# A change to a kernel

A Trainium2 kernel in raw Bass. Each change is traced through the code before it is run; then its result is given, and at the end why.

## The inputs

From the reference program:

~~~python
kernel_name = 'mk_gnn_preln_d4_gnn_r32_743ca8'
~~~

The reference program's inputs, by name, type and shape:

~~~text
x: float32 [625, 512]
src: int32 [20000]
dst: int32 [20000]
edge_type_10: int32 [20000]
edge_weight: float32 [20000]
node_vec1: float32 [625, 1]
L0_gnn_W1: float32 [512, 512]
L0_gnn_b1: float32 [512]
L0_gnn_W2: float32 [512, 512]
L0_gnn_b2: float32 [512]
L1_gnn_W1: float32 [512, 64]
L1_gnn_b1: float32 [64]
L1_gnn_W2: float32 [64, 512]
L1_gnn_b2: float32 [512]
L2_gnn_f_w1: float32 [64, 16]
L2_gnn_f_b1: float32 [16]
L2_gnn_f_w2: float32 [16, 16]
L2_gnn_f_b2: float32 [16]
L2_gnn_s1_w: float32 [4, 16, 512]
L2_gnn_s1_b: float32 [4, 512]
L2_gnn_b1_w: float32 [4, 16, 512]
L2_gnn_b1_b: float32 [4, 512]
L2_gnn_wq: float32 [4, 512, 512]
L2_gnn_bq: float32 [4, 512]
L2_gnn_wk: float32 [4, 512, 512]
L2_gnn_bk: float32 [4, 512]
L2_gnn_wv: float32 [4, 512, 512]
L2_gnn_bv: float32 [4, 512]
L2_gnn_wo: float32 [4, 512, 512]
L2_gnn_bo: float32 [4, 512]
L2_gnn_s2_w: float32 [4, 16, 512]
L2_gnn_s2_b: float32 [4, 512]
L2_gnn_b2_w: float32 [4, 16, 512]
L2_gnn_b2_b: float32 [4, 512]
L2_gnn_m_w1: float32 [4, 512, 512]
L2_gnn_m_b1: float32 [4, 512]
L2_gnn_m_w2: float32 [4, 512, 512]
L2_gnn_m_b2: float32 [4, 512]
L3_gnn_Wq: float32 [2, 512, 512]
L3_gnn_bq: float32 [2, 512]
L3_gnn_Wk: float32 [2, 512, 512]
L3_gnn_bk: float32 [2, 512]
L3_gnn_Wv: float32 [2, 512, 512]
L3_gnn_bv: float32 [2, 512]
L3_gnn_Ws: float32 [2, 512, 512]
L3_gnn_bs: float32 [2, 512]
L3_gnn_W1: float32 [512, 1024]
L3_gnn_b1: float32 [1024]
L3_gnn_W2: float32 [1024, 512]
L3_gnn_b2: float32 [512]
L3_gnn_ln_g: float32 [512]
L3_gnn_ln_b: float32 [512]
~~~

## The kernel

This version passes the check below. Parts that the changes do not touch are left out, as marked.

~~~python
from contextlib import ExitStack
import concourse.bass as bass
import numpy as np
from concourse import mybir
FP32, F32R = mybir.dt.float32, mybir.dt.float32r
BF16, FP16, I32 = mybir.dt.bfloat16, mybir.dt.float16, mybir.dt.int32
ALU = mybir.AluOpType
ACT = mybir.ActivationFunctionType
N, D, E = 625, 512, 20000
TILES, R = 5, 125
C = D // 128
H2 = 314
W = 2 * H2
SLOTS = 4
PASSES = ((0, 0), (0, 1), (1, 0))
NOEDGE = -1.0e30
EPS = 1e-5
BLOCKS, HEADS2 = 4, 4
LAYERS, HEADS3 = 2, 8
SCALE2, SCALE3 = float(np.sqrt(D // HEADS2)), float(np.sqrt(D // HEADS3))
HID = 64
RING_P = 5
SMALL_RING = 8
COND = 16
ET = E // R
# ... lines 26 to 32 stand in the diff
        self.at, self.uses = {}, [0] * SLOTS
        for i, n in enumerate(names):
            if n != "-":
                assert n not in self.at, n
                self.at[n] = (i % SLOTS, self.uses[i % SLOTS])
                self.uses[i % SLOTS] += 1
        self.before = list(counts)
        counts[:] = [b + times * n for b, n in zip(counts, self.uses)]
    def count(self, name, it):
        s, k = self.at[name]
        return it * self.uses[s] + (self.before[s] + k)
# ... lines 44 to 55 left out
    def __init__(self, sem, per_body=0):
        self.sem, self.per_body, self.n, self.it = sem, per_body, 0, 0
# ... lines 58 to 60 left out
    def done(self, ins):
        ins.then_inc(self.sem, 1)
        self.n += 1
# ... lines 64 to 99 left out
spo0 scale:s0_0 ws2 scale:s0_1 spo1 scale:s0_2 spo2 scale:s0_3 scale:s0_4 row1:0 scale:s1_0 row1:1 scale:s1_1
row1:2 row1:3 scale:s1_2 scale:s1_3 row1:4 scale:s1_4 scale:s2_0 scale:s2_1 scale:s2_2 scale:s2_3 spp0
scale:s2_4 spf0 spp1 scale:s3_0 scale:s3_1 scale:s3_2 scale:s3_3 scale:s3_4 spo3 rstd:n2_0 spf1 spp2 rstd:n2_1
# ... lines 103 to 137 left out
spw0 spw1 scale:s0_0 scale:s0_1 spw2 scale:s0_2 spw3 scale:s0_3 scale:s0_4 scale:s1_0 scale:s1_1 scale:s1_2
scale:s1_3 scale:s1_4 scale:s2_0 scale:s2_1 scale:s2_2 scale:s2_3 scale:s2_4 scale:s3_0 scale:s3_1 scale:s3_2
scale:s3_3 scale:s3_4 scale:s4_0 scale:s4_1 scale:s4_2 scale:s4_3 scale:s4_4 spq0 spq1 scale:s5_0 scale:s5_1
scale:s5_2 scale:s5_3 spk0 spk1 scale:s5_4 scale:s6_0 spv0 spv1 scale:s6_1 scale:s6_2 scale:s6_3 scale:s6_4
scale:s7_0 scale:s7_1 scale:s7_2 scale:s7_3 scale:s7_4 spv2 spv3 spq2 spq3 spk2 spk3
# ... lines 143 to 149 left out
def build(nc, a, out):
    sizes = dict(res=10240, mask=12576, w0=16384, w1=16384, w2=16384, yt=20480, qk=20096, v=20480,
                 p=12576, pt=25120, ot=20096, ws=8192, cond=2528, rows=6144, small=4096)
# ... lines 153 to 157 left out
    def sb(name, region, shape, dtype=FP32, skip=0):
        return nc.alloc_sbuf_tensor_at(name, shape, dtype, offset=at[region] + skip, align_bytes=16)
# ... lines 160 to 169 left out
    def wide(s, p0=0, p1=128):
        return ps[s][p0:p1, :].rearrange("p (a b) -> p a b", a=2)[:, :, 0:H2]
# ... lines 172 to 180 left out
    ident = small("ident", [128, 128])
# ... lines 182 to 201 left out
    vtmp = sb("vtmp", "ot", [R, 2, D])
# ... lines 203 to 209 left out
    pt = pair("pt", "pt", [R, TILES, W])
    ot = pair("ot", "ot", [128, C, W])
# ... lines 212 to 215 left out
    def sem(name):
        return nc.alloc_semaphore(name)
# ... lines 218 to 222 left out
    def matmul3(pe, out_ap, lhs, rhs, count, ready=None):
        for kk in range(count):
# ... lines 225 to 228 left out
            for n, (i, j) in enumerate(PASSES):
# ... lines 230 to 232 left out
    def pe_wide(pe, jobs, name, it, lhs, rhs, count, m=128, ready=None, parts=(0, 1)):
        s = jobs.acquire(pe, name, it) if 0 in parts else jobs.at[name][0]
        for half in parts:
            ins = matmul3(pe, ps[s][0:m, 512 * half:512 * half + H2], lhs,
                          lambda j, kk: rhs(j, kk)[:, H2 * half:H2 * half + H2], count, None if half else ready)
# ... lines 238 to 242 left out
    def pe_transposes(pe, jobs, name, it, source, count, rows_in, rows_out):
        s = jobs.acquire(pe, name, it)
        for b in range(count):
            ins = pe.transpose(ps[s][0:rows_out, 128 * b:128 * b + rows_in], source(b),
                               ident[0:rows_in, 0:rows_in])
        ins.then_inc(jobs.filled[s], 1)
    def t_slice(t):
        return slice(t * R, (t + 1) * R)
    def proj(weights, act):
        return (lambda c: (lambda i, kk: weights[i][:, kk, c * 128:(c + 1) * 128])), (lambda j, kk: act[j][:, kk, :])
    def split_weights(pool, steps, slot, split_sem, pieces=range(C), cols=D):
        for kk in pieces:
            own(pool)
            steps.done(pool.tensor_scalar(w[slot][0][:, kk, 0:cols], w_raw[slot][:, kk, 0:cols], 1.0, 1.0,
                                          ALU.mult, ALU.mult))
# ... lines 258 to 265 left out
    def pool_rstd(pool, steps, t, rstd_done):
        own(pool)
        steps.done(pool.tensor_scalar(rstd[:, t:t + 1], mv[:, t, 1:2], EPS, 1.0, ALU.add, ALU.mult))
# ... lines 269 to 272 left out
        pool.tensor_scalar(nmr[:, t:t + 1], mv[:, t, 0:1], rstd[:, t:t + 1], -1.0, ALU.mult,
                           ALU.mult).then_inc(rstd_done, 1)
    def act_hi(act, jobs, name, it, out_ap, in_ap, hi_done, bias=0.0):
        jobs.wait_filled(act, name, it)
        act.activation(out_ap, in_ap, ACT.Identity, bias=bias).then_inc(hi_done, 1)
    def pe_scores(pe, jobs, h, t, it, qs, ks, r0, r1):
        pe_wide(pe, jobs, f"s{h}_{t}", it, lambda i, kk: qs[i][r0:r1, t_slice(t)], lambda j, kk: ks[j][r0:r1, :], 1, R)
# ... lines 280 to 283 left out
    def pe_values(pe, jobs, h, c, it, parts=(0, 1), order=()):
        for part in parts:
# ... lines 286 to 289 left out
            pe_wide(pe, jobs, f"pv{h}", it, lambda i, kk: v[i][:, kk, c * 128:(c + 1) * 128],
                    lambda j, kk: pt[j][:, kk, :], TILES, parts=(part,))
    def dve_scores(dve, jobs, u, it, scale):
# ... lines 293 to 296 left out
        dve.tensor_tensor_reduce(out=halves(prob[:, u % RING_P, :]), in0=wide(s, 0, R),
                                 in1=halves(mask[:, u % TILES, :]), scale=-scale, scalar=1e20, op0=ALU.add,
                                 op1=ALU.min, accum_out=low[:, o:o + 1]).then_inc(jobs.drained[s], 1)
    def act_exp(act, jobs, u, it, exp_done):
        jobs.wait_drained(act, f"s{u // TILES}_{u % TILES}", it)
        o = u % SMALL_RING
        act.activation(prob[:, u % RING_P, :], prob[:, u % RING_P, :], ACT.Exp, bias=low[:, o:o + 1], scale=-1.0,
                       accum_out=denom[:, o:o + 1]).then_inc(exp_done, 1)
    def dve_inverse(dve, steps, u, it, units, exp_done, rinv_done):
        dve.wait_ge(exp_done, it * units + u + 1)
        o = u % SMALL_RING
        steps.done(dve.tensor_scalar(rinv[:, o:o + 1], denom[:, o:o + 1], 1e-16, None, ALU.add))
        steps.wait(dve)
        dve.reciprocal(rinv[:, o:o + 1], rinv[:, o:o + 1]).then_inc(rinv_done, 1)
    def pool_inverse(pool, steps, u, ready):
# ... lines 312 to 314 left out
        steps.done(pool.tensor_scalar(rinv[:, o:o + 1], denom[:, o:o + 1], 1e-16, 1.0, ALU.add, ALU.mult))
        steps.wait(pool)
        steps.done(pool.tensor_tensor(rinv[:, o:o + 1], rinv[:, o:o + 1], neg_one[:, :], ALU.pow))
    def pool_scale(pool, u, it, units, rinv_done, scaled, count=None):
# ... lines 319 to 321 left out
        pool.tensor_scalar(prob[:, u % RING_P, :], prob[:, u % RING_P, :], rinv[:, o:o + 1], 1.0, ALU.mult,
                           ALU.mult).then_inc(scaled, 1)
    def pt_view(part, t):
        return pt[part][:, :, t_slice(t)]
    cnt = sb("cnt", "p", [R, TILES, W])
    cnt_i = cnt[:].bitcast(I32)
    ids = [sb(n, "rows", [R, ET], I32, skip) for n, skip in (("dst_i", 0), ("src_i", 640))]
    dstf = sb("dstf", "rows", [R, ET], FP32, 1280)
    srcf = sb("srcf", "rows", [R, ET], FP32, 1920)
    srcm = sb("srcm", "rows", [R, ET], FP32, 2560)
    srcv = sb("srcv", "rows", [R, ET], FP32, 3200)
    upper = sb("upper", "rows", [R, ET], FP32, 3840)
    node = sb("node", "qk", [R, W], FP16)
    OH = 8
# ... lines 336 to 348 stand in the diff
    s_ids, s_x, s_node, s_idf = sem("ids_loaded"), sem("x_loaded"), sem("node_made"), sem("ids_ready")
# ... lines 350 to 356 stand in the diff
    s_st, s_rs, s_hn, s_hh, s_hl = sem("a_stats"), sem("a_rstd"), sem("a_norm"), sem("a_hhi"), sem("a_hlo")
    s_pa, s_va = sem("a_pool_steps"), sem("a_dve_steps")
    s_ws0 = [sem(f"l0_w{n}_split") for n in range(3)]
    def column(dst, src):
        return dst, src
    with nc.Block() as block:
        @block.sync
        def _(sp):
            sp.dma_start(ids[0][:], a["dst"].rearrange("(p t) -> p t", t=ET)).then_inc(s_ids, 16)
            sp.dma_start(ids[1][:], a["src"].rearrange("(p t) -> p t", t=ET)).then_inc(s_ids, 16)
            sp.dma_start(x[:], a["x"].rearrange("(t p) f -> p t f", p=R)).then_inc(s_x, 16)
            sp.wait_ge(s_x, 16)
            for n, name in enumerate(("L0_gnn_W1", "L0_gnn_W2")):
                sp.dma_start(w_raw[n][:], a[name].rearrange("(c p) n -> p c n", p=128)).then_inc(s_wl[n], 16)
            with nc.allow_non_contiguous_dma("bias columns"):
# ... lines 372 to 374 left out
                    src = a[name] if pat == 1 else a[name].rearrange("b n -> (b n)")
                    sp.dma_start(dst[:], src.rearrange("(c p) -> p c", p=128)).then_inc(s_small, 16)
            sp.wait_ge(s_small, 8 * 16)
        @block.gpsimd
        def _(pool):
            steps = Steps(s_pa)
            pool.iota(node[:], [[1, W]], base=0, channel_multiplier=0,
                      allow_small_or_imprecise_dtypes=True).then_inc(s_node, 1)
            steps.done(pool.memset(ident[:], 0.0))
            steps.done(pool.memset(cnt[:], 0.0))
            steps.wait(pool)
# ... lines 386 to 405 stand in the diff
                pool.wait_ge(s_st, t + 1)
                pool_rstd(pool, steps, t, s_rs)
            for c in range(CHUNKS):
                add(c)
                if c < 2:
                    pool.wait_ge(s_wl[c], 16)
                    split_weights(pool, steps, c, s_ws0[c])
        @block.vector
        def _(dve):
            steps = Steps(s_va)
# ... lines 416 to 419 left out
            steps.done(dve.tensor_scalar(upper[:], srcf[:], float(H2), None, ALU.is_ge))
            steps.wait(dve)
            dve.tensor_scalar(srcv[:], upper[:], PACK - 1, 1.0, ALU.mult, ALU.add).then_inc(s_idf, 1)
            dve.scalar_tensor_tensor(out=srcm[:], in0=upper[:], scalar=-float(H2), in1=srcf[:], op0=ALU.mult,
                                     op1=ALU.add).then_inc(s_idf, 1)
            dve.wait_ge(s_idf, 3)
            dve.tensor_scalar(nsrcm[:], srcm[:], -1.0, None, ALU.mult).then_inc(s_idf, 1)
            dve.tensor_scalar(nsrcv[:], srcv[:], -1.0, None, ALU.mult).then_inc(s_idf, 1)
            dve.wait_ge(s_node, 1)
            def onehots(tile, o, first):
                if not first:
                    dve.wait_ge(s_ohu, tile - OH + 1)
                dve.tensor_scalar(oh_d[:, o, :], node[:], dstf[:, bass.ds(tile, 1)], None,
                                  ALU.is_equal).then_inc(s_oh, 1)
                if o not in OHA:
                    dve.tensor_scalar(oh_s[:, o, :], node[:, 0:H2], srcm[:, bass.ds(tile, 1)],
# ... lines 436 to 459 stand in the diff
                if c == 1:
                    for t in range(TILES):
                        dve.wait_ge(s_hh, t + 1)
                        dve.tensor_tensor(h_pair[1][:, t, :], res[:, t, :], h_pair[0][:, t, :].bitcast(FP32),
                                          ALU.subtract).then_inc(s_hl, 1)
            for m in range(TILES + 1):
                if m < TILES:
# ... lines 467 to 473 stand in the diff
            act.wait_ge(s_idf, 5)
            act.wait_ge(s_node, 1)
            def move(c):
                for m in range(TILES):
# ... lines 478 to 487 stand in the diff
                    act.activation(away[:, n, :], node[:, 0:H2], ACT.Abs,
                                   bias=nsrcm[:, bass.ds(tile, 1)]).then_inc(s_away, 1)
                    act.wait_ge(s_away, nth + 1)
                    if not first:
                        act.wait_ge(s_ohu, tile - OH + 1)
# ... lines 493 to 501 stand in the diff
                    for t in range(TILES):
                        act.wait_ge(s_rs, t + 1)
                        act.activation(res[:, t, :], x[:, t, :], ACT.Relu, bias=nmr[:, t:t + 1],
                                       scale=rstd[:, t:t + 1]).then_inc(s_hn, 1)
                        act.wait_ge(s_hn, t + 1)
                        act.activation(h_pair[0][:, t, :], res[:, t, :], ACT.Copy).then_inc(s_hh, 1)
                    onehots(c, 3)
                else:
                    with act.Fori(2, CT // OH) as j:
                        onehots(c, j)
            move(CHUNKS - 1)
            for m in range(TILES):
                act.wait_ge(s_last, m + 1)
                act.activation(cnt[:, m, H2:W], cnt_i[:, m, H2:W], ACT.Copy).then_inc(s_float, 1)
        @block.tensor
        def _(pe):
            before = [sum(1 if p in OHA else 2 for p in range(o + 1)) for o in range(OH)]
            by_act = [sum(p in OHA for p in range(o + 1)) for o in range(OH)]
            GROUPS = CT // OH
            def ready(c, j, o):
                pe.wait_ge(s_oh, j * before[-1] + (c * GROUPS * before[-1] + before[o]))
                if by_act[o]:
                    pe.wait_ge(s_oha, j * by_act[-1] + (c * GROUPS * by_act[-1] + by_act[o]))
            def count(c, o, m, start=False, stop=False):
                return pe.matmul(bank((c * TILES + m) % 8), oh_d[:, o, t_slice(m)], oh_s[:, o, :], start=start, stop=stop)
            def edge_tile(c, j, o, stop=False):
                ready(c, j, o)
                for m in range(TILES):
                    ins = count(c, o, m, stop=stop)
                ins.then_inc(s_ohu, 1)
            for c in range(CHUNKS):
                FREE = range(3) if c else range(TILES)
                for o in range(2):
                    ready(c, 0, o)
# ... lines 536 to 542 stand in the diff
                ins.then_inc(s_ohu, 2)
                for o in range(2, OH):
                    edge_tile(c, 0, o)
                with pe.Fori(1, GROUPS - 1) as j:
                    for o in range(OH):
                        edge_tile(c, j, o)
                if c < CHUNKS - 1:
                    for o in range(OH):
                        edge_tile(c, GROUPS - 1, o, o == OH - 1)
                    pe.wait_ge(s_ohu, (c + 1) * CT)
                    pe.sem_inc(s_cf, TILES)
                else:
                    for m in range(TILES):
# ... lines 556 to 559 left out
                        ins.then_inc(s_cf, 1)
    bi = pair("bi", "pt", [R, TILES, W])
    ai_hi = sb("ai_hi", "ot", [R, TILES, W], F32R)
    ai_lo = sb("ai_lo", "ot", [R, 3, W], F32R, TILES * W * 4)
# ... lines 564 to 571 left out
    r_sum = sb("r_sum", "pt", [R, TILES, HID], FP32, 8 * W * 4)
# ... lines 573 to 581 left out
    noise = sb("noise", "pt", [64, W])
    phase = sb("phase", "pt", [64, W], FP32, W * 4)
    turns = sb("turns", "pt", [64, W], I32, 2 * W * 4)
    angle = sb("angle", "pt", [64, W], FP32, 3 * W * 4)
    emb = sb("emb", "pt", [64, W], FP32, 4 * W * 4)
    pre = sb("pre", "pt", [COND, W], FP32, 5 * W * 4)
    sig = sb("sig", "pt", [COND, W], FP32, 6 * W * 4)
    CONST = 8 * W * 4 + TILES * HID * 4
    act1 = sb("act1", "pt", [32, W], FP32, CONST)
    f_w1 = sb("f_w1", "pt", [64, COND], FP32, CONST + W * 4)
    f_w2 = sb("f_w2", "pt", [COND + 1, 128], FP32, CONST + W * 4 + 64)
    f_b1 = sb("f_b1", "pt", [COND, 1], FP32, CONST + W * 4 + 592)
    freq = sb("freq", "pt", [64, 1], FP32, CONST + W * 4 + 624)
    quarter = sb("quarter", "pt", [64, 1], FP32, CONST + W * 4 + 656)
    shift = sb("shift", "pt", [64, 1], FP32, CONST + W * 4 + 688)
# ... lines 597 to 621 left out
    def load_ws(sp, which, it):
        for quad in range(4):
            for n, kind in enumerate("sb"):
                sp.dma_start(ws_raw[32 * quad:32 * quad + COND, n, :],
                             block_of(f"L2_gnn_{kind}{which}_w", it).rearrange("a c n -> (a c) n")).then_inc(s_wsl, 16)
                sp.dma_start(ws_raw[32 * quad + COND:32 * quad + COND + 1, n, :],
                             block_of(f"L2_gnn_{kind}{which}_b", it)).then_inc(s_wsl, 16)
    WS_DMAS = 16
    def split_ws(pool, steps):
        own(pool)
        steps.done(pool.tensor_scalar(ws[:], ws_raw[:], 1.0, 1.0, ALU.mult, ALU.mult))
# ... lines 633 to 638 left out
    with nc.Block() as block:
        @block.sync
        def _(sp):
# ... lines 642 to 669 left out
            sp.dma_start(mask_spill, cnt[:]).then_inc(s_sp, 16)
# ... lines 671 to 677 left out
        def _(pool):
# ... lines 679 to 686 left out
            for t in range(TILES):
                steps.done(pool.tensor_scalar(ai(0, t), cnt[:, t, :], 1.0, 1.0, ALU.mult, ALU.mult))
                steps.wait(pool)
                pool.tensor_tensor(ai(1, t), cnt[:, t, :], ai(0, t).bitcast(FP32),
                                   ALU.subtract).then_inc(s_ai, 1)
            pool.wait_ge(s_row, 16)
            for t in range(TILES):
                pool.tensor_tensor(x[:, t, :], x[:, t, :], b2row[:], ALU.add).then_inc(s_xb, 1)
            pool.wait_ge(s_wl[2], 48)
            steps.done(pool.tensor_scalar(w_l1[1][:, 0:W2COL + D], w_l1[0][:, 0:W2COL + D], 1.0, 1.0, ALU.mult,
                                          ALU.mult))
# ... lines 698 to 715 left out
            pool.tensor_scalar(freq[:], freq[:], float(np.float32(2 * np.pi / 16)), 1.0, ALU.mult,
                               ALU.mult).then_inc(s_k, 1)
# ... lines 718 to 736 left out
            for part in pt:
# ... lines 738 to 740 left out
        def _(act):
# ... lines 742 to 745 left out
            for t in range(TILES):
                s = jobs.wait_filled(act, f"b{t}")
                act.activation(mask[:, t, 0:N].rearrange("p (a b) -> p a b", a=TILES), blocks(s, TILES, R),
                               ACT.Copy).then_inc(s_hn, 1)
                act.activation(bi[0][:, t, 0:N].rearrange("p (a b) -> p a b", a=TILES), blocks(s, TILES, R),
                               ACT.Copy).then_inc(s_hi, 1)
# ... lines 752 to 756 left out
            for c in range(C):
# ... lines 758 to 760 left out
                act.activation(halves(rtmp[:, c % 2, :]), wide(s), ACT.Relu,
                               bias=b0c[:, c:c + 1]).then_inc(jobs.drained[s], 1)
# ... lines 763 to 767 left out
            act.activation(halves(pre[:]), wide(s, 0, COND), ACT.Identity, bias=f_b1[:, 0:1]).then_inc(jobs.drained[s], 1)
            jobs.wait_drained(act, "c1")
            act.activation(sig[:], pre[:], ACT.Exp, scale=-1.0).then_inc(s_ex, 1)
            for t in range(TILES + 1):
                if t < TILES:
                    act.wait_ge(s_rs, t + 1)
                    act.activation(res[:, t, :], x[:, t, :], ACT.Relu, bias=nmr[:, t:t + 1],
                                   scale=rstd[:, t:t + 1]).then_inc(s_hn, 1)
                if t > 0:
                    s = jobs.at[f"y{t - 1}"][0]
                    act_hi(act, jobs, f"y{t - 1}", 0, ht1[0][:, :, t_slice(t - 1)], blocks(s, C), s_hi)
# ... lines 779 to 781 left out
            act.activation(halves(cond[:]), wide(s), ACT.Copy).then_inc(s_c2, 1)
            for t in range(TILES):
                act.wait_ge(s_rs, TILES + t + 1)
                act.activation(res[:, t, :], x[:, t, :], ACT.Relu, bias=nmr[:, t:t + 1],
                               scale=rstd[:, t:t + 1]).then_inc(s_hn, 1)
        @block.vector
        def _(dve):
# ... lines 789 to 796 left out
            def make_mask(n):
                counts, over, t = (mask, SCALE2, n) if n < TILES else (cnt, SCALE3, n - TILES)
# ... lines 799 to 802 left out
                diagonal = counts[:, t, t_slice(t)]
                steps.done(dve.tensor_tensor(diagonal, diagonal, ident[0:R, 0:R], ALU.subtract))
# ... lines 805 to 809 left out
                steps.done(dve.tensor_scalar(counts[:, t, :], counts[:, t, :], 0.0, NOEDGE, ALU.is_equal, ALU.mult))
                steps.wait(dve)
                dve.wait_ge(s_ln, n + 1)
                dve.scalar_tensor_tensor(out=counts[:, t, :], in0=scratch[:], scalar=over, in1=counts[:, t, :],
                                         op0=ALU.mult, op1=ALU.add).then_inc(s_m, 1)
            def embed_noise():
                dve.wait_ge(s_in, 48)
                dve.wait_ge(s_k, 4)
                steps.done(dve.tensor_scalar(phase[:], noise[:], freq[:, 0:1], None, ALU.mult))
                steps.wait(dve)
                steps.done(dve.tensor_scalar(turns[:], phase[:], float(1 / (2 * np.pi)), quarter[:, 0:1], ALU.mult,
                                             ALU.add))
                steps.wait(dve)
                steps.done(dve.scalar_tensor_tensor(out=angle[:], in0=turns[:], scalar=-TWO_PI_HIGH, in1=phase[:],
                                                    op0=ALU.mult, op1=ALU.add))
                steps.wait(dve)
                steps.done(dve.scalar_tensor_tensor(out=phase[:], in0=turns[:], scalar=-TWO_PI_LOW, in1=angle[:],
                                                    op0=ALU.mult, op1=ALU.add))
                steps.wait(dve)
                steps.done(dve.tensor_scalar(angle[:], phase[:], shift[:, 0:1], 3.14159, ALU.add, ALU.min))
                steps.wait(dve)
                dve.tensor_scalar(phase[:], angle[:], -3.14159, None, ALU.max).then_inc(s_ang, 1)
            def act_one():
                dve.wait_ge(s_ex, 1)
                steps.done(dve.tensor_scalar(sig[:], sig[:], 1.0, None, ALU.add))
# ... lines 835 to 837 left out
                dve.tensor_tensor(act1[0:COND, :], pre[:], sig[:], ALU.mult).then_inc(s_a1, 1)
# ... lines 839 to 856 left out
            def residual(name, t):
                s = jobs.wait_filled(dve, name)
                dve.tensor_tensor(x[:, t, :], ps[s][0:R, 0:D], x[:, t, :], ALU.add).then_inc(jobs.drained[s], 1)
            def lo_y(t):
                lo(f"y{t}", ht1[1][:, :, t_slice(t)], lambda s: blocks(s, C), ht1[0][:, :, t_slice(t)])
# ... lines 862 to 872 left out
            dve.tensor_tensor(r_sum[:], ps[s][0:R, 0:TILES * HID].rearrange("p (a b) -> p a b", a=TILES),
                              b1row[:].rearrange("p (a b) -> p a b", a=1).to_broadcast([R, TILES, HID]),
                              ALU.add).then_inc(jobs.drained[s], 1)
# ... lines 876 to 897 left out
        def _(pe):
            for t in range(TILES):
                pe_transposes(pe, jobs, f"b{t}", 0, lambda b: cnt[:, b, t_slice(t)], TILES, R, R)
# ... lines 901 to 908 left out
            def condition(name):
                s = jobs.acquire(pe, name)
                for half in range(2):
                    cols = slice(half * H2, half * H2 + H2)
                    if name == "c1":
                        ins = pe.matmul(ps[s][0:COND, 512 * half:512 * half + H2], f_w1[:], emb[:, cols], start=True,
                                        stop=True)
                    else:
                        ins = pe.matmul(ps[s][:, 512 * half:512 * half + H2], f_w2[:], act1[0:COND + 1, cols],
                                        start=True, stop=True)
                ins.then_inc(jobs.filled[s], 1)
            def r_tile(t):
                jobs.wait_drained(pe, f"y{t}")
                return matmul3(pe, ps[r_slot][0:R, t * HID:(t + 1) * HID], lambda i, kk: ht1[i][:, kk, t_slice(t)],
                               lambda j, kk: w_l1[1 + j][:, kk * HID:(kk + 1) * HID], C)
            for name in tail[:-2]:
                t = int(name[1]) if name != "r" else 0
                if name[0] == "o":
                    pe_natural(pe, jobs, name, 0, lambda i, kk: ft[i][:, kk, t_slice(t)],
# ... lines 928 to 949 left out
            for t in range(TILES):
                pe_natural(pe, jobs, f"p{t}", 0, lambda i, kk: gt[i][:, t_slice(t)],
# ... lines 952 to 961 left out
    enc = sb("enc", "ot", [128, C, W])
    acc = sb("acc", "ot", [128, C, W], FP32, C * W * 4)
# ... lines 964 to 983 left out
    qd = [[sb(f"q_{p}{n}_doubled", "qk", [128, W], F32R, (2 * n + i) * W * 4) for i, p in enumerate("eo")] for n in range(2)]
    kd = [[sb(f"k_{p}{n}_both", "qk", [128, W], F32R, (4 + 2 * n + i) * W * 4) for i, p in enumerate("eo")] for n in range(2)]
    ql = [[sb(f"q_{p}{n}_low", "ws", [128, W], F32R, (2 * n + i) * W * 4) for i, p in enumerate("eo")] for n in range(2)]
    def load_row3(sp, n, src):
        sp.dma_start(rows[n][:], src).then_inc(s_row3[n], 16)
    xe = sb("xe", "pt", [R, TILES, D])
# ... lines 990 to 995 left out
    hi_index = {n: i for i, n in enumerate(hi_order)}
# ... lines 997 to 1007 left out
    def norm_count(which, it):
        return it * 2 * TILES + (which - 1) * TILES
# ... lines 1010 to 1013 left out
    def middle_sp(sp):
        for n, name in enumerate(("L2_gnn_bv", "L2_gnn_bo", "L2_gnn_m_b2")):
# ... lines 1016 to 1061 left out
    def pool_rstd_only(pool, steps, count, t):
        pool.wait_ge(s_st, count + (t + 1))
        own(pool)
        steps.done(pool.tensor_scalar(rstd[:, t:t + 1], mv[:, t, 1:2], EPS, 1.0, ALU.add, ALU.mult))
# ... lines 1066 to 1068 left out
    def middle_pool(pool):
        first = Steps(s_pm1)
        loop = Steps(s_pm, 2 * TILES + 2 * 2 + 6 * C)
        last = Steps(s_pm2)
        def weights(steps, n, it, loads, pieces=range(C)):
            pool.wait_ge(s_wl2[n], it * 32 + 16 * loads)
            split_weights(pool, steps, n, s_wsp[n], pieces)
        for t in range(TILES):
            pool_rstd_only(pool, first, norm_count(1, 0), t)
        weights(first, 1, 0, 1)
        weights(first, 2, 0, 1)
        def run(it, jobs, at, more):
            steps = loop if more else last
            steps.body(it if more else 0)
            def add_row(n, t, done):
                pool.wait_ge(s_rows[n], it * 16 + 16)
                pool.tensor_tensor(res[:, t, :], res[:, t, :], rows[n][:], ALU.add).then_inc(done, 1)
            for op in LOOP_POOL:
# ... lines 1087 to 1089 left out
                if kind == "scale":
# ... lines 1091 to 1110 left out
            else:
                pool.wait_ge(s_x, 16)
                for t in range(TILES):
                    pool.wait_ge(s_xb2, it * TILES + t + 1)
                    pool.tensor_tensor(res[:, t, :], res[:, t, :], xe[:, t, :], ALU.add).then_inc(s_xin, 1)
# ... lines 1116 to 1118 left out
                for n, (even, odd) in enumerate(ql):
# ... lines 1120 to 1134 left out
                for part in pt:
                    pool.memset(part[:, :, N:W].bitcast(FP32), 0.0).then_inc(s_ptpad, 1)
        body(pool, run)
    def add_residual(dve, jobs, at, name, t):
        s = jobs.wait_filled(dve, name, at)
        dve.tensor_tensor(res[:, t, :], ps[s][0:R, 0:D], res[:, t, :], ALU.add).then_inc(jobs.drained[s], 1)
    def scale_part(dve, jobs, at, name, t, count, s_y):
# ... lines 1142 to 1145 left out
        s_y.done(dve.scalar_tensor_tensor(out=y0[:, t % 2, :], in0=res[:, t, :], scalar=mv[:, t, 0:1], in1=ps[s][0:R, 0:D],
                                          op0=ALU.subtract, op1=ALU.mult))
    def shift_part(dve, jobs, at, name, t, count, s_y):
# ... lines 1149 to 1153 left out
        dve.scalar_tensor_tensor(out=y2[:, t % 2, :], in0=y0[:, t % 2, :], scalar=rstd[:, t:t + 1], in1=ps[s][0:R, D:2 * D],
                                 op0=ALU.mult, op1=ALU.add).then_inc(jobs.drained[s], 1)
    def norm_lo(dve, jobs, at, name, t, count):
        dve.wait_ge(s_hi, count)
        s = jobs.at[name][0]
        dve.tensor_tensor(yt[1][:, :, t_slice(t)], blocks(s, C), yt[0][:, :, t_slice(t)].bitcast(FP32),
                          ALU.subtract).then_inc(jobs.drained[s], 1)
    def e_lo(dve, t):
        dve.wait_ge(s_eh, t + 1)
        s = last_jobs.at[f"e{t}"][0]
        dve.tensor_tensor(yt[1][:, :, t_slice(t)], blocks(s, C), yt[0][:, :, t_slice(t)].bitcast(FP32),
                          ALU.subtract).then_inc(last_jobs.drained[s], 1)
    def v_bias3(dve, jobs, layer, t):
# ... lines 1167 to 1170 left out
        dve.tensor_tensor(xn[:, t % 2, :], ps[s][0:R, 0:D], rows[0][:], ALU.add).then_inc(jobs.drained[s], 1)
# ... lines 1172 to 1175 left out
    def v_bias(dve, jobs, at, block, t):
# ... lines 1177 to 1180 left out
        dve.tensor_tensor(vtmp[:, t % 2, :], ps[s][0:R, 0:D], rows[0][:], ALU.add).then_inc(jobs.drained[s], 1)
# ... lines 1182 to 1185 left out
    def middle_dve(dve):
        first = Steps(s_vm1)
        for t in range(TILES):
            dve_stats(dve, first, t, res[:, t, :], s_st)
        for t in range(TILES):
            scale_part(dve, first_jobs, 0, f"n1_{t}", t, norm_count(1, 0), first)
            if t > 0:
                norm_lo(dve, first_jobs, 0, f"a1_{t - 1}", t - 1, t)
            shift_part(dve, first_jobs, 0, f"n1_{t}", t, norm_count(1, 0), first)
# ... lines 1195 to 1204 left out
        last = Steps(s_vm2)
        def run(it, jobs, at, more):
            steps = loop if more else last
# ... lines 1208 to 1211 left out
            for op in LOOP_DVE:
# ... lines 1213 to 1216 left out
                if kind == "sc":
# ... lines 1218 to 1221 left out
                    dve.tensor_tensor_reduce(out=halves(prob[:, u % RING_P, :]), in0=wide(s, 0, R),
                                             in1=halves(mask[:, u % TILES, :]), scale=-1 / SCALE2, scalar=1e20,
                                             op0=ALU.add, op1=ALU.min,
# ... lines 1225 to 1231 left out
                elif kind == "lo" and name[0] in "qk":
                    s = wait_hi(name)
                    buf, bias = (q, bq2) if name[0] == "q" else (k, bk2)
                    dve.scalar_tensor_tensor(out=halves(buf[t % 2][1][:]), in0=wide(s),
                                             scalar=bias[:, bass.ds(it * C + t, 1)],
                                             in1=halves(buf[t % 2][0][:]).bitcast(FP32), op0=ALU.add,
                                             op1=ALU.subtract).then_inc(jobs.drained[s], 1)
                elif kind == "lo" and name[0] == "p":
                    s = wait_hi(name)
                    dve.tensor_tensor(halves(ot[1][:, t, :]), wide(s), halves(ot[0][:, t, :]).bitcast(FP32),
# ... lines 1242 to 1284 left out
    def v_hi3(act, jobs, layer, t):
        jobs.wait_drained(act, f"v{t}")
        act.activation(vs_hi(t), by_head(xn[:, t % 2, :]), ACT.Copy).then_inc(s_vh3, 1)
    def v_hi(act, jobs, at, block, t):
# ... lines 1289 to 1291 left out
        act.activation(v[0][:, t, :], vtmp[:, t % 2, :], ACT.Copy).then_inc(s_vh, 1)
    def middle_act(act):
        act.wait_ge(s_xs, TILES * 16)
        for name in first_norm:
            t = int(name[-1])
            s = first_jobs.at[name][0]
            if name[0] == "a":
                act_hi(act, first_jobs, name, 0, yt[0][:, :, t_slice(t)], blocks(s, C), s_hi)
            elif name[0] == "v":
                v_hi(act, first_jobs, 0, 0, t)
        def run(it, jobs, at, more):
            for op in LOOP_ACT:
# ... lines 1304 to 1307 left out
                if kind == "exp":
# ... lines 1309 to 1311 left out
                    act.activation(prob[:, u % RING_P, :], prob[:, u % RING_P, :], ACT.Exp, bias=low[:, o:o + 1],
                                   scale=-1.0, accum_out=denom[:, o:o + 1]).then_inc(s_ex, 1)
                elif kind == "relu":
                    jobs.wait_filled(act, name, at)
                    act.activation(wide(s), wide(s), ACT.Relu, bias=bm2[:, bass.ds(it * C + t, 1)]).then_inc(s_fr, 1)
                elif kind == "vh":
                    v_hi(act, jobs, at, it + 1, t)
                elif name[0] == "f":
                    act.wait_ge(s_fr, it * C + f_order.index(name) + 1)
                    act.activation(halves(ht[0][:, t, :]), wide(s), ACT.Copy).then_inc(s_fh, 1)
                elif name[0] in "qk":
                    buf, bias = (q, bq2) if name[0] == "q" else (k, bk2)
                    act_hi(act, jobs, name, at, halves(buf[t % 2][0][:]), wide(s), s_hi, bias[:, bass.ds(it * C + t, 1)])
                elif name[0] == "t":
                    act_hi(act, jobs, name, at, pt_view(0, t), blocks(s, TILES, R), s_hi)
                elif name[0] == "p":
                    act_hi(act, jobs, name, at, halves(ot[0][:, t, :]), wide(s), s_hi)
                else:
                    act_hi(act, jobs, name, at, yt[0][:, :, t_slice(t)], blocks(s, C), s_hi)
        body(act, run)
        for name in ("N0", "e0", "N1", "e1", "N2", "e2", "N3", "v0", "e3", "N4", "v1", "v2", "e4", "v3", "v4"):
            t = int(name[1])
            if name[0] == "N":
                act.wait_ge(s_rs, norm_count(1, BLOCKS) + t + 1)
                act.activation(xe[:, t, :], res[:, t, :], ACT.Relu, bias=nmr[:, t:t + 1],
                               scale=rstd[:, t:t + 1]).then_inc(s_hn, 1)
            elif name[0] == "e":
                s = last_jobs.wait_filled(act, name)
                act.activation(enc[:, :, t_slice(t)], blocks(s, C), ACT.Copy).then_inc(s_enc, 1)
                act.activation(yt[0][:, :, t_slice(t)], blocks(s, C), ACT.Copy).then_inc(s_eh, 1)
            else:
                v_hi3(act, last_jobs, 0, t)
    def middle_pe(pe):
        def weights_ready(n, block, which):
            pe.wait_ge(s_wsp[n], block * 2 * C + which * C)
        lhs_q, rhs_y = proj(w[1], yt)
        lhs_k, _ = proj(w[2], yt)
        def modulation(jobs, at, name, block):
# ... lines 1350 to 1352 left out
            for n in range(2):
                ins = pe.matmul(ps[s][0:R, D * n:D * n + D], cond[:, t_slice(t)], ws[:, n, :], start=True, stop=True)
# ... lines 1355 to 1363 left out
        def first_values(name):
# ... lines 1365 to 1368 left out
            pe_natural(pe, last_jobs, name, 0, lambda i, kk: yt[i][:, kk, t_slice(t)],
                       lambda j, kk: w[0][j][:, kk, :], C)
        def natural_piece(jobs, at, name, parts, lhs, rhs, t):
            s = jobs.acquire(pe, name, at) if 0 in parts else jobs.at[name][0]
            for kk in [*range(C - 1)] * (0 in parts) + [C - 1] * (1 in parts):
                for n, (i, j) in enumerate(PASSES):
                    ins = pe.matmul(ps[s][0:R, 0:D], lhs[i][:, kk, t_slice(t)], rhs[j][:, kk, :],
# ... lines 1376 to 1380 left out
        def v_tile(jobs, at, name, block):
# ... lines 1382 to 1385 left out
            pe_natural(pe, jobs, name, at, lambda i, kk: yt[i][:, kk, t_slice(t)],
# ... lines 1387 to 1394 left out
        def run(it, jobs, at, more):
            for name in loop_steps if more else last_steps:
# ... lines 1397 to 1430 left out
                elif kind == "o":
# ... lines 1432 to 1438 left out
                    natural_piece(jobs, at, name, parts, ot, w[0], t)
# ... lines 1440 to 1457 left out
    def layers_sp(sp):
        for it, jobs in enumerate(layer_jobs):
# ... lines 1460 to 1482 left out
    def layers_pool(pool):
        steps = Steps(s_pt)
        for it in range(LAYERS):
            for op in LAYER_POOL:
                if op[:5] == "scale":
# ... lines 1488 to 1495 left out
    def layers_dve(dve):
        steps = Steps(s_vt)
        for it, jobs in enumerate(layer_jobs):
            def wait_hi(name):
                dve.wait_ge(s_hi3, it * len(hi_order3) + hi_order3.index(name) + 1)
            for op in LAYER_DVE:
# ... lines 1502 to 1514 left out
                elif kind == "lo":
# ... lines 1516 to 1519 left out
                    if name[0] == "q":
                        high, lower, l0, bias = qd[c % 2][odd], ql[c % 2][odd], p0, bq3
                    else:
                        high, lower, l0, bias = kd[c % 2][odd], kd[c % 2][odd], 64 - p0, bk3
                    dve.scalar_tensor_tensor(out=halves(lower[l0:l0 + 64, :]), in0=wide(s, p0, p1),
                                             scalar=bias[p0:p1, b:b + 1], in1=halves(high[p0:p1, :]).bitcast(FP32),
                                             op0=ALU.add, op1=ALU.subtract).then_inc(jobs.drained[s] if odd else s_even, 1)
                elif kind == "acw":
# ... lines 1528 to 1532 left out
                    dve.scalar_tensor_tensor(out=halves(acc[:, c, :]), in0=wide(s), scalar=bs3[:, it * C + c:it * C + c + 1],
                                             in1=halves(enc[:, c, :]), op0=ALU.add, op1=ALU.add).then_inc(jobs.drained[s], 1)
                elif kind == "acp":
# ... lines 1536 to 1540 left out
                    steps.done(dve.tensor_tensor(into, wide(s, p0, p0 + 64), into, ALU.add))
                    steps.wait(dve)
                    dve.tensor_tensor(into, wide(s, 64 - p0, 128 - p0), into, ALU.add).then_inc(jobs.drained[s], 1)
# ... lines 1544 to 1554 left out
    def layers_act(act):
        for it, jobs in enumerate(layer_jobs):
            for op in LAYER_ACT:
# ... lines 1558 to 1564 left out
                elif kind == "hi":
                    c, odd = int(name[1]), int(name[2] == "o")
                    p0, p1 = 64 * odd, 64 * odd + 64
                    buf, bias = (qd, bq3) if name[0] == "q" else (kd, bk3)
                    act_hi(act, jobs, name[:2], 0, halves(buf[c % 2][odd][p0:p1, :]), wide(jobs.at[name[:2]][0], p0, p1),
                           s_hi3, bias[p0:p1, it * C + c:it * C + c + 1])
                elif kind == "du":
# ... lines 1572 to 1574 left out
                    act.activation(high[64 - 64 * odd:128 - 64 * odd, :], high[64 * odd:64 * odd + 64, :].bitcast(FP32),
                                   ACT.Copy).then_inc(s_du, 1)
                elif it + 1 == LAYERS:
                    continue
                elif kind == "xh":
                    c = int(name)
                    if c == 0:
                        for last in (f"q{C - 1}", f"k{C - 1}", f"w{C - 1}"):
                            jobs.wait_filled(act, last)
                    jobs.wait_drained(act, f"pv{2 * c + 1}")
                    act.activation(yt[0][:, c, :], acc[:, c, :], ACT.Copy).then_inc(s_xh, 1)
                else:
                    v_hi3(act, jobs, it + 1, int(name[1]))
    def layers_pe(pe):
        for it, jobs in enumerate(layer_jobs):
            ops = {n: proj(w[slot], yt) for n, slot in (("q", 1), ("k", 2), ("w", 0))}
            def values(name, parts):
# ... lines 1592 to 1598 left out
                for kk in [*range(C - 1)] * (0 in parts) + [C - 1] * (1 in parts):
                    for n, (i, j) in enumerate(PASSES):
                        ins = pe.matmul(ps[s][0:R, 0:D], yt[i][:, kk, t_slice(t)], w[0][j][:, kk, :],
# ... lines 1602 to 1604 left out
            for name in LAYER_PE:
# ... lines 1606 to 1618 left out
                elif kind == "s":
# ... lines 1620 to 1631 left out
                    for half in range(2):
                        for n, part in enumerate((qd, ql)):
                            ins = pe.matmul(ps[s][0:R, 512 * half:512 * half + H2], part[c % 2][odd][:, t_slice(t)],
                                            kd[c % 2][odd][:, H2 * half:H2 * half + H2], start=n == 0, stop=n == 1)
# ... lines 1636 to 1640 left out
                else:
# ... lines 1642 to 1646 left out
                    for part in parts:
                        tiles = [f"t{h}_{t}" for t in range(TILES)][0:(3, TILES)[part]]
                        jobs.wait_drained(pe, max(tiles, key=lo_order3.index))
                        for kk in range(TILES):
                            both = vs[:, kk, h // 2, 2 * (h % 2):2 * (h % 2) + 2, :].rearrange("p e f -> p (e f)")
                            for j in range(2):
                                ins = pe.matmul(ps[s][:, 512 * part:512 * part + H2], both,
                                                pt[j][:, kk, H2 * part:H2 * part + H2],
# ... lines 1655 to 1678 left out
    z = sb("z", "pt", [R, TILES, D])
    nrm = sb("nrm", "pt", [R, TILES, D], FP32, TILES * D * 4)
# ... lines 1681 to 1689 left out
    def lo_t(dve, t):
        dve.wait_ge(s_hi, t + 1)
        s = jobs.at[f"a{t}"][0]
        dve.tensor_tensor(yt[1][:, :, t_slice(t)], blocks(s, C), yt[0][:, :, t_slice(t)].bitcast(FP32),
                          ALU.subtract).then_inc(jobs.drained[s], 1)
    def hi_t(act, t):
        s = jobs.at[f"a{t}"][0]
        act_hi(act, jobs, f"a{t}", 0, yt[0][:, :, t_slice(t)], blocks(s, C), s_hi)
    with nc.Block() as block:
# ... lines 1699 to 1711 left out
        def _(pool):
# ... lines 1713 to 1718 left out
            for t in range(TILES):
                pool.tensor_tensor(xo[:, t, :], xo[:, t, :], res[:, t, :], ALU.add).then_inc(s_xs, 1)
                jobs.wait_filled(pool, f"a{t}")
                pool.tensor_tensor(nrm[:, t, :], nrm[:, t, :], rows[0][:], ALU.add).then_inc(s_nb, 1)
# ... lines 1723 to 1730 left out
        def _(dve):
            steps = Steps(s_vd_)
            def affine(t, n, out_ap):
# ... lines 1734 to 1736 left out
                steps.done(dve.tensor_tensor(y1[:], xn[:, t % 2, :], rows[1][:], ALU.mult))
                steps.wait(dve)
                dve.tensor_tensor(out_ap, y1[:], rows[2][:], ALU.add).then_inc(s_n, 1)
# ... lines 1740 to 1756 left out
            def result(t):
                affine(t, 1, y2[:, t % 2, :])
                dve.wait_ge(s_n, TILES + t + 1)
                dve.tensor_tensor(xo[:, t, :], y2[:, t % 2, :], xo[:, t, :], ALU.add).then_inc(s_o, 1)
            for t in range(TILES):
                s = jobs.wait_filled(dve, f"p{t}")
                dve.tensor_tensor(z[:, t, :], ps[s][0:R, 0:D], nrm[:, t, :], ALU.add).then_inc(jobs.drained[s], 1)
# ... lines 1764 to 1773 left out
        def _(act):
            for t in range(TILES):
                s = jobs.wait_filled(act, f"n{t}")
                act.activation(z[:, t, :], ps[s][0:R, 0:D], ACT.Copy).then_inc(jobs.drained[s], 1)
            def normalise(t, n):
# ... lines 1779 to 1781 left out
                act.activation(xn[:, t % 2, :], z[:, t, :], ACT.Identity, bias=nmr[:, t:t + 1],
                               scale=rstd[:, t:t + 1]).then_inc(s_hn, 1)
# ... lines 1784 to 1788 left out
            for c in range(2 * C):
# ... lines 1790 to 1792 left out
                act.activation(halves(ftmp[:, c % 2, :]), wide(s), ACT.Relu,
                               bias=b1c3[:, c:c + 1]).then_inc(jobs.drained[s], 1)
# ... lines 1795 to 1797 left out
        def _(pe):
            for t in range(TILES):
                pe_transposes(pe, jobs, f"n{t}", 0, lambda b: acc[:, b, t_slice(t)], C, 128, R)
# ... lines 1801 to 1819 left out
            for t in range(TILES):
                pe_natural(pe, jobs, f"p{t}", 0, lambda i, kk: ut[i][:, kk, t_slice(t)],
# ... lines 1822 to 1842 left out
~~~

## The check

Each version is built for the chip and then run in the instruction-level simulator with its race detector on. The run must end, and the outputs must be finite and agree with the reference within bounds. A version can fail by a data race, a semaphore race, a deadlock, NaN or inf, wrong values, a read of memory that it has not written, or a refusal by the build. The simulator fills memory that was never written with NaN and refuses most reads of bytes that still belong to an earlier tile.

## Change 1, to the kernel above

~~~diff
--- before.py
+++ after.py
@@ -26,7 +26,6 @@
 CHUNKS = 5
 CT = ET // CHUNKS
 PACK = float(1 << 12)
-BITS = 12
 class Jobs:
     def __init__(self, ring, names, times=1):
         self.filled, self.drained, counts = ring
@@ -336,13 +335,13 @@
     oh_d = sb("oh_d", "qk", [R, OH, W], BF16, 1280)
     oh_s = sb("oh_s", "qk", [R, OH, H2], BF16, 1280 + OH * W * 2)
     HALF = TILES * H2 * 4 + 8
-    OHA = (2, 5)
+    OHA = (1, 3, 5, 7)
     nsrcm = sb("nsrcm", "rows", [R, ET], FP32, 4480)
     nsrcv = sb("nsrcv", "rows", [R, ET], FP32, 5120)
     away = sb("away", "qk", [R, len(OHA), H2], BF16, 1280 + OH * W * 2 + OH * H2 * 2)
-    words = sb("words", "pt", [R, TILES, H2], I32)
+    offset = sb("offset", "pt", [R, 1])
     above = sb("above", "ot", [R, TILES, H2], I32)
-    below = sb("below", "ot", [R, TILES, H2], I32, HALF)
+    below = sb("below", "ot", [R, TILES, H2], FP32, HALF)
     h_pair = pair("h", "yt", [R, TILES, D])
     def bank(n, cols=H2):
         return ps[n // 2][0:R, 512 * (n % 2):512 * (n % 2) + cols]
@@ -350,7 +349,7 @@
     s_wl = [sem(f"w{n}_loaded") for n in range(3)]
     s_small = sem("columns_loaded")
     s_oh, s_oha, s_away, s_ohu = sem("onehots_ready"), sem("onehots_of_act_ready"), sem("distances"), sem("onehots_used")
-    s_cf, s_words = sem("counts_filled"), sem("counts_moved")
+    s_cf = sem("counts_filled")
     s_last, s_float = sem("last_counts_added"), sem("counts_as_floats")
     s_above, s_below = sem("counts_above"), sem("counts_below")
     s_added, s_zero = sem("counts_added"), sem("counts_set")
@@ -386,20 +385,26 @@
             steps.done(pool.affine_select(out=ident[:], in_=ident[:], compare_op=ALU.not_equal, fill=1.0, base=0,
                                           pattern=[[-1, 128]], channel_multiplier=1))
             steps.done(pool.memset(neg_half[:], -0.5))
+            steps.done(pool.memset(offset[:], -0.49))
             steps.done(pool.memset(neg_one[:], -1.0))
             steps.wait(pool)
             for m in range(TILES):
-                pool.tensor_copy(cnt_i[:, m, t_slice(m)], ident[0:R, 0:R]).then_inc(s_zero, 1)
+                first, last = m * R, (m + 1) * R
+                middle = min(max(first, H2), last)
+                if middle > first:
+                    pool.tensor_copy(cnt[:, m, first:middle], ident[0:R, 0:middle - first]).then_inc(s_zero, 1)
+                if middle < last:
+                    pool.tensor_copy(cnt_i[:, m, middle:last], ident[0:R, middle - first:R]).then_inc(s_zero, 1)
             def add(c):
                 for m in range(TILES):
                     n = c * TILES + m
-                    before = (s_zero, TILES) if c == 0 else (s_added, 2 * (n - TILES) + 2)
+                    before = (s_zero, TILES + 1) if c == 0 else (s_added, 2 * (n - TILES) + 2)
                     pool.wait_ge(*before)
-                    pool.wait_ge(s_above, n + 1)
                     if c < CHUNKS - 1:
                         pool.wait_ge(s_below, n + 1)
-                        pool.tensor_tensor(cnt_i[:, m, 0:H2], cnt_i[:, m, 0:H2], below[:, m, :],
+                        pool.tensor_tensor(cnt[:, m, 0:H2], cnt[:, m, 0:H2], below[:, m, :],
                                            ALU.add).then_inc(s_added, 1)
+                    pool.wait_ge(s_above, n + 1)
                     pool.tensor_tensor(cnt_i[:, m, H2:W], cnt_i[:, m, H2:W], above[:, m, :],
                                        ALU.add).then_inc(s_added if c < CHUNKS - 1 else s_last, 1)
             for t in range(TILES):
@@ -436,24 +441,23 @@
                                       srcv[:, bass.ds(tile, 1)], ALU.is_equal, ALU.mult).then_inc(s_oh, 1)
             def unpack(c, m):
                 n = c * TILES + m
-                dve.wait_ge(s_words, n + 1)
+                dve.wait_ge(s_above, n + 1)
                 if c > 0:
                     dve.wait_ge(s_added, 2 * (n - TILES) + 2)
-                dve.tensor_scalar(above[:, m, :], words[:, m, :], BITS, None,
-                                  ALU.logical_shift_right).then_inc(s_above, 1)
-                dve.tensor_scalar(below[:, m, :], words[:, m, :], (1 << BITS) - 1, None,
-                                  ALU.bitwise_and).then_inc(s_below, 1)
+                dve.scalar_tensor_tensor(out=below[:, m, :], in0=above[:, m, :], scalar=-PACK, in1=bank(n % 8),
+                                         op0=ALU.mult, op1=ALU.add).then_inc(s_below, 1)
             for c in range(CHUNKS):
                 for o in range(OH):
                     onehots(c * CT + o, o, c == 0)
+                    if c > 0 and o == TILES - 1:
+                        for m in range(TILES):
+                            unpack(c - 1, m)
                 for o in range(OH):
                     onehots(c * CT + OH + o, o, False)
                     if c == 0 and o >= OH - TILES:
                         if o == OH - TILES:
                             dve.wait_ge(s_x, 16)
                         dve_stats(dve, steps, o + TILES - OH, x[:, o + TILES - OH, :], s_st)
-                    if c > 0 and o < TILES:
-                        unpack(c - 1, o)
                 with dve.Fori(2, CT // OH) as j:
                     for o in range(OH):
                         onehots(j * OH + (c * CT + o), o, False)
@@ -467,7 +471,7 @@
                     unpack(CHUNKS - 1, m)
                 if m > 0:
                     dve.wait_ge(s_below, (CHUNKS - 1) * TILES + m)
-                    dve.tensor_tensor(cnt[:, m - 1, 0:H2], cnt_i[:, m - 1, 0:H2], below[:, m - 1, :],
+                    dve.tensor_tensor(cnt[:, m - 1, 0:H2], cnt[:, m - 1, 0:H2], below[:, m - 1, :],
                                       ALU.add).then_inc(s_float, 1)
         @block.scalar
         def _(act):
@@ -478,10 +482,12 @@
                     n = c * TILES + m
                     act.wait_ge(s_cf, n + 1 if c == CHUNKS - 1 else (c + 1) * TILES)
                     if c > 0:
-                        act.wait_ge(s_below, n - TILES + 1)
-                    act.activation(words[:, m, :], bank(n % 8), ACT.Copy).then_inc(s_words, 1)
-            def onehots(c, j, first=False):
-                for n, o in enumerate(OHA):
+                        act.wait_ge(s_added, 2 * (n - TILES) + 2)
+                    act.activation(above[:, m, :], bank(n % 8), ACT.Identity, bias=offset[:, 0:1],
+                                   scale=1 / PACK).then_inc(s_above, 1)
+            def onehots(c, j, first=False, which=range(len(OHA))):
+                for n in which:
+                    o = OHA[n]
                     tile, nth = j * OH + (c * CT + o), j * len(OHA) + (c * (CT // OH) * len(OHA) + n)
                     if not first:
                         act.wait_ge(s_oha, nth - len(OHA) + 1)
@@ -493,9 +499,10 @@
                     act.activation(oh_s[:, o, :], away[:, n, :], ACT.Relu, bias=srcv[:, bass.ds(tile, 1)],
                                    scale=nsrcv[:, bass.ds(tile, 1)]).then_inc(s_oha, 1)
             for c in range(CHUNKS):
-                onehots(c, 0, c == 0)
+                onehots(c, 0, c == 0, range(2))
                 if c > 0:
                     move(c - 1)
+                onehots(c, 0, c == 0, range(2, len(OHA)))
                 onehots(c, 1)
                 if c == 0:
                     onehots(c, 2)
@@ -536,7 +543,7 @@
                     for m in FREE:
                         ins = count(c, o, m, start=o == 0)
                 if c > 0:
-                    pe.wait_ge(s_words, (c + 1) * TILES - 8)
+                    pe.wait_ge(s_below, (c + 1) * TILES - 8)
                     for o in range(2):
                         for m in range(3, TILES):
                             ins = count(c, o, m, start=o == 0)
~~~

### Trace

**Step 1. The hunks in order.**
- `BITS` is removed.
- `OHA` goes from 2 to 4 ring places, so `away` grows. `words` is replaced by a [R,1] `offset` at `pt`+0. `below` becomes FP32.
- `s_words` is removed.
- Pool: `offset` is set to -0.49. The identity is copied in parts, split at column H2 = 314. `s_zero` is awaited to TILES + 1. The low half is added in FP32 to `cnt`.
- DVE: `unpack` reads `above` and a PSUM bank and writes `below`. All five unpacks stand after `o == TILES - 1`.
- DVE tail: it adds `cnt` rather than `cnt_i`.
- ACT: `move` writes `above` with scale 1/PACK and a bias. The one-hots of group 0 are split around `move`.
- PE: `s_below` replaces `s_words` in the wait for banks.

**Step 2. Space.** `node` takes 1256 of its 1280 bytes. `away` starts at 1280 + 8·628·2 + 8·314·2 = 16352 and takes 4·314·2 = 2512, ending at 18864 against `qk`=20096. In `ot`, `above` takes 6280 bytes, `below` starts at 6288 and ends at 12568 of 20096. `offset` replaces a larger tile in `pt`. All fit.

**Step 3. Who writes `offset` before ACT reads it?** Pool runs `steps.done(pool.memset(offset[:], -0.49))`, then `steps.wait(pool)`, later `pool_rstd(pool, steps, t, s_rs)`. ACT reads `offset` first in `move(0)`, at c = 1. By then ACT has passed `act.wait_ge(s_rs, t + 1)` for all five t in its c = 0 trip. Pool raised those only after its own wait on the memset, so the chain is complete.

**Step 4. Identity parts.**
- m=0: 0..125, middle 125, one copy into `cnt`.
- m=1: 125..250, one copy.
- m=2: 250..375, middle 314, two copies of 64 and 61 columns.
- m=3: middle = 375 = first, one copy into `cnt_i`.
- m=4: middle 500, one copy.

That is six increments, and `(s_zero, TILES + 1)` asks for six. The zero memset has the same bits in both views. Columns below 314 are floats and those above are integers, exactly the split used by `add`.

**Step 5. Arithmetic.** A word is low + 4096·high. ACT computes high + low/4096 − 0.49 and writes I32. With rounding to nearest, the result is high for any low below about 4055. With truncation a count of one (0.51) would become 0. Which happens? The Trainium skill does not say for ACT. The printed code does show an I32 write from float: `turns` is written by DVE and then `angle` subtracts turns·2π and is clamped at ±3.14159, which gives a right angle only if the write rounds to nearest. ACT is likely to convert alike, but this stays the numerical residue.

Then `below` = −4096·high + word is exact in FP32, since words stay far under 2^24 for sparse random edges. The operands are an I32 SBUF input, one PSUM input and an FP32 output. The PSUM page allows a VectorE instruction one tensor input from PSUM, so this is legal.

**Step 6. Reuse of `above` and `below`.** ACT writes `above[m]` for n ≥ 5 after `s_added` ≥ 2(n−5)+2. For n=5 that is 2: Pool has done both adds of n=0, and the first of these waited for `s_below` 1, which DVE raised after reading `above[0]`. Both readers are covered. DVE overwrites `below[m]` after the same `s_added` value. For n=20, both ask for 32, which Pool reaches at n=15. The final total is 40, and Pool's c=4 wait at m=4 asks for 2·19+2 = 40.

**Step 7. PSUM banks: does PE overwrite one that DVE still reads?** n uses bank n % 8.
- c=1: n=5,6,7 are fresh. n=8,9 take banks 0,1 after `s_below` ≥ 2, which covers n=0,1.
- c=2: n=10,11,12 take banks 2,3,4 with no direct wait on n=2..4. PE first passes `ready(2, 0, 0)`, `s_oh` ≥ 8·12+2 = 98, raised by DVE in its c=2 trip. `unpack(0, ...)` stands in DVE's c=1 trip, earlier on that queue. The PSUM page states VectorE's queue is strict FIFO, and the VectorE page says a next op does not start until the pipe empties. It warns that this does not make a read-after-write safe, but here an earlier read is followed by a later completion, so the read has ended.
- c=2, n=13,14: banks 5,6, `s_below` ≥ 7.
- c=3: n=15..17 follow the c=2 unpacks of 7..9. n=18,19 wait for 12, covering 10,11.
- c=4: n=20..22 follow 12..14. n=23,24 wait for 17, covering 15,16.

ACT's own read of each bank precedes DVE's, by `dve.wait_ge(s_above, n + 1)`, so the two never share a bank. ACT moves on to a different one.

**Step 8. Deadlock.** At c=1 DVE writes tiles 32..36, needing `s_ohu` up to 29, all from chunk 0. It then waits for `s_above`. ACT reaches `move(0)` after places 1 and 3, tiles 33 and 35, needing `s_ohu` ≤ 28. `move(0)` needs `s_cf` = 5, raised by PE at the end of chunk 0, whose one-hots are all issued earlier. PE in chunk 1 needs tiles 32,33 (`s_oha` ≥ 17, the first ACT one-hot), then `s_below` ≥ 2, which follows from `move(0)`. No cycle.

A middle trip, c=3: `move(2)` waits for `s_added` of chunk 1, from Pool's `add(1)`, which needs chunk 1's unpacks, done by DVE at c=2. Pool between them waits only for weight loads. At the end, `unpack(4, m)` needs `s_above` 21.., from `move(4)` and `s_cf`. PE's last loop is partly left out.

**Step 9. One-hot counts.** `before` becomes [2,3,5,6,8,9,11,12] and `by_act` [0,1,1,2,2,3,3,4], both computed from `OHA`. ACT's `nth` is 4j+16c+n, in program order 0,1, move, 2,3. `away[n]` is reused after `s_oha` ≥ nth−3, the release by nth−4. These agree.

**Step 10. Tail.** DVE adds `cnt[:, m-1, 0:H2]` after `unpack(4, m-1)` waited for `s_added` 2(14+m)+2, covering Pool's last write there, and after `s_below` 20+m, its own write. ACT converts only H2:W after `s_last`. `s_float` still receives ten. Every counter keeps one incrementing engine. No printed line still names `s_words` or `BITS`.

**Step 11. Weighing.** No fault was found. The riskiest new access is DVE's read of banks 2..4 at c=1 against PE's c=2 writes, closed by `pe.wait_ge(s_oh, ...)` in `ready` with DVE's FIFO order. The remaining doubt is ACT's float-to-I32 rounding. The forecast is that the version passes.

Verdict before the run: it passes the check (chance of passing: 87 in 100).

### Result

The version passed the check. It also gave the right result on a Trainium2 chip.

## Why change 1 passed

A near version deadlocked:

~~~text
DeadlockException: Deadlock detected!
simulate(): machine quiescent with 29 timeline(s) still parked — deadlock:
  core 0 I-1334: parked on SemWait { wait: SyncWait { sync_type: semaphore, id: 112, ant_name: Some("onehots_used"), wait_mode: sem_ge_imm, wait_value: Some(34), wait_reg: None }, receive_overhead_ns: 8 }
  core 0 I-207: parked on SemWait { wait: SyncWait { sync_type: semaphore, id: 117, ant_name: Some("counts_below"), wait_mode: sem_ge_imm, wait_value: Some(1), wait_reg: None }, receive_overhead_ns: 35 }
[cut]
~~~

From that version to this one:

~~~diff
--- before.py
+++ after.py
@@ -450,4 +450,7 @@
                 for o in range(OH):
                     onehots(c * CT + o, o, c == 0)
+                    if c > 0 and o == TILES - 1:
+                        for m in range(TILES):
+                            unpack(c - 1, m)
                 for o in range(OH):
                     onehots(c * CT + OH + o, o, False)
@@ -456,6 +459,4 @@
                             dve.wait_ge(s_x, 16)
                         dve_stats(dve, steps, o + TILES - OH, x[:, o + TILES - OH, :], s_st)
-                    if c > 0 and o < TILES:
-                        unpack(c - 1, o)
                 with dve.Fori(2, CT // OH) as j:
                     for o in range(OH):
@@ -485,6 +486,7 @@
                     act.activation(above[:, m, :], bank(n % 8), ACT.Identity, bias=offset[:, 0:1],
                                    scale=1 / PACK).then_inc(s_above, 1)
-            def onehots(c, j, first=False):
-                for n, o in enumerate(OHA):
+            def onehots(c, j, first=False, which=range(len(OHA))):
+                for n in which:
+                    o = OHA[n]
                     tile, nth = j * OH + (c * CT + o), j * len(OHA) + (c * (CT // OH) * len(OHA) + n)
                     if not first:
@@ -498,7 +500,8 @@
                                    scale=nsrcv[:, bass.ds(tile, 1)]).then_inc(s_oha, 1)
             for c in range(CHUNKS):
-                onehots(c, 0, c == 0)
+                onehots(c, 0, c == 0, range(2))
                 if c > 0:
                     move(c - 1)
+                onehots(c, 0, c == 0, range(2, len(OHA)))
                 onehots(c, 1)
                 if c == 0:
~~~

The place most easily broken is the cycle between PE and DVE. The change makes PE, in chunk 1, wait for `pe.wait_ge(s_below, (c + 1) * TILES - 8)`, which is 2, before `ins.then_inc(s_ohu, 2)`. DVE raises `s_below` in `unpack`, and each one-hot of tile 40 or later needs `s_ohu` of at least 33, while chunk 0 leaves it at 32.

The near version called `unpack(c - 1, o)` after `onehots(c * CT + OH + o, o, False)`, so after tile 40. By the code, DVE stops on 33, PE on `s_below` 2, and neither moves. The message fits: `counts_below` is awaited at 1, likely by Pool's `add(0)`, so no unpack had run. The wait for 34 on `onehots_used` is tile 41, likely ACT's, since DVE would already stop at 33. DVE's and PE's own waits are not in the printed part.

Here `if c > 0 and o == TILES - 1` puts all five unpacks after tile 36, whose wait is 29. ACT's `move(0)` needs only `s_cf` 5, from chunk 0. The split of ACT's one-hots around `move` does not bear on this cycle: even tile 39 needs only 32. The rule comes from the code: one engine's instructions wait in program order.

The trace in hindsight. The forecast was right; step 8 decided it by putting `move(0)` and the unpacks ahead of PE's wait for `s_below` 2.

Step 10 is false in "Every counter keeps one incrementing engine": `s_float` is raised five times by DVE and five by ACT. Step 7 gives "a next op does not start until the pipe empties" without the VectorE page's exception that an op not held starts earlier.

Step 5's `turns` argument guesses at left-out values of `quarter` and `shift`. The simulator and the reported chip run support rounding to nearest for these inputs. Its limit is about 4055, and a chunk holds only 4000 edges. Step 8's claim that Pool waits only for weight loads leaves out `steps.wait(pool)` in `split_weights`, a wait on Pool's own steps.

To carry over. When a bank-reuse wait is moved to a counter raised by the engine that also makes the waiter's operands, check that this engine reaches the increments before any of its own waits that depend on the waiter's next step.
